# A change to a kernel

A Trainium2 kernel in raw Bass. Each change is traced through the code before it is run; then its result is given, and at the end why.

## The inputs

From the reference program:

~~~python
kernel_name = 'mk_adaln_d2_jaxref_r8_3db664'
~~~

The reference program's inputs, by name, type and shape:

~~~text
L0_attn_x: float32 [32, 256, 128]
L0_attn_Wq: float32 [128, 128]
L0_attn_Wk: float32 [32, 128]
L0_attn_Wv: float32 [32, 128]
L0_attn_Wo: float32 [128, 128]
L0_attn_E: float32 [255, 8]
L0_ffn_Wg: float32 [16, 128]
L0_ffn_W1: float32 [16, 128, 128]
L0_ffn_b1: float32 [16, 128]
L0_ffn_W2: float32 [16, 128, 128]
L0_ffn_b2: float32 [16, 128]
L0_ffn_W3: float32 [16, 128, 128]
L0_ffn_b3: float32 [16, 128]
L0_c: float32 [32, 128]
L0_wmod: float32 [128, 768]
L1_attn_W_in: float32 [512, 128]
L1_attn_conv_w: float32 [256, 1, 4]
L1_attn_conv_b: float32 [256]
L1_attn_W_x: float32 [40, 256]
L1_attn_W_dt: float32 [256, 8]
L1_attn_b_dt: float32 [256]
L1_attn_A_log: float32 [256, 16]
L1_attn_D_param: float32 [256]
L1_attn_W_out: float32 [128, 256]
L1_ffn_weight: float32 [128, 128]
L1_ffn_aux_weight1: float32 [128, 128]
L1_ffn_aux_weight2: float32 [128, 128]
L1_ffn_bias: float32 [128]
L1_c: float32 [32, 128]
L1_wmod: float32 [128, 768]
~~~

## The kernel

This version passes the check below. Parts that the changes do not touch are left out, as marked.

~~~python
from contextlib import ExitStack
import concourse.bass as bass
from concourse import mybir
F32 = mybir.dt.float32
BF16 = mybir.dt.bfloat16
I32 = mybir.dt.int32
ALU = mybir.AluOpType
ACT = mybir.ActivationFunctionType
AX_X = mybir.AxisListType.X
P = 128
B, T, D = 32, 256, 128
PAIRS = B // 2
TOK = 2 * T
TILES = TOK // P
EPS = 1e-5
H, G, HD = 16, 4, 8
QB = 8
NB = T // QB
KROWS = G * HD
QROWS = KROWS + QB * HD
MAX_POS = 128
CHUNKS = 2 * NB // 2
GROUPS = 4
CPG = CHUNKS // GROUPS
BPG = 2 * CPG
PIECES = 4
NE, NG, TOPK, TOPG, ROUTE_SCALE = 16, 4, 4, 2, 2.5
# ... lines 28 to 42 stand in the diff
    ("ffn_w_t", (P, D)), ("ffn_a1", (P, D)), ("ffn_a2", (P, D)), ("ffn_b", (P, 1)),
# ... lines 44 to 50 stand in the diff
        def sb(name, shape, dt=F32):
            return ctx.enter_context(nc.sbuf_tensor(name, shape, dt))
        def sem(name):
            s = ctx.enter_context(nc.semaphore(name))
            sems.append(s)
            return s
        bank = [ctx.enter_context(nc.psum_tensor(f"bank{k}", [P, 512], F32)) for k in range(8)]
        wq_rep = sb("wq_rep", [P, H, QROWS])
        wk_t = sb("wk_t", [P, KROWS])
        wv_t = sb("wv_t", [P, P])
        wo_x = sb("wo_x", [P, G, D])
        wg_t = sb("wg_t", [P, P])
        w1_t = sb("w1_t", [P, NE, P])
        w3_t = sb("w3_t", [P, NE, P])
# ... lines 65 to 71 stand in the diff
        wx_bc = sb("wx_bc", [P, NH, SROWS])
        w_dtx = sb("w_dtx", [P, NH, DI])
        b_dt = sb("b_dt", [P, NH])
        neg_a = sb("neg_a", [P, NH * NS])
        d_par = sb("d_par", [P, NH])
        wout_t = sb("wout_t", [P, NH, D])
        ffn_w = sb("ffn_w", [P, D])
        ffn_b = sb("ffn_b", [P, 1])
        ident = sb("ident", [P, P])
# ... lines 81 to 84 left out
        sel_n = sb("sel_n", [SROWS, 32, P], BF16)
# ... lines 86 to 108 left out
        y_a = sb("y_a", [P, TOK])
# ... lines 110 to 117 left out
        h_b = sb("h_b", [P, TOK])
        y_b = sb("y_b", [P, TOK])
        xn_b = y_b[:, :].rearrange("p (t d) -> p t d", t=TILES)
        st_f = sb("st_f", [P, TILES, 6])
        mv_f = sb("mv_f", [P, TILES, 2])
        sd_f = sb("sd_f", [P, TILES])
        rstd_f = sb("rstd_f", [P, TILES])
        nw_f = sb("nw_f", [P, TILES])
        h_f = sb("h_f", [P, TOK])
        dg = h_f[:, :].rearrange("p (i c) -> p i c", i=BPG)
# ... lines 128 to 133 stand in the diff
        equal = sb("equal", [P, TILES, NE])
        prefix = sb("prefix", [P, TILES, NE])
        top8 = sb("top8", [P, TILES, 8])
        few = sb("few", [P, TILES])
        gmax = sb("gmax", [P, TILES, NG])
# ... lines 139 to 146 stand in the diff
        dt_s = sb("dt_s", [P, NH, TOK])
        dt_x = sb("dt_x", [P, NH, TOK])
# ... lines 149 to 158 stand in the diff
        act_t = cut(CONV + 1024, 1024).rearrange("p (h t) -> p h t", h=NH)
        act_z = cut(CONV + 2048, 1024).rearrange("p (h t) -> p h t", h=NH)
        gz_t = cut(CONV + 3072, 1024).rearrange("p (h t) -> p h t", h=NH)
        sp_e = acc
        sp_l = act_t
        sp_u = act_z
        sp_r = gz_t
        bc_rest = cut(5120, 512)
        da = [cut(k * 1024, 1024).rearrange("p (h t) -> p h t", h=NH) for k in range(2)]
        ring = [cut(2048 + k * 1024, 1024).rearrange("p (h t) -> p h t", h=NH) for k in range(3)]
        spare = probs_t[:, :, :, :].rearrange("p k i c -> p (k i c)")
        ring += [spare[:, k * 1024:(k + 1) * 1024].rearrange("p (h t) -> p h t", h=NH) for k in range(RING - 3)]
        c_s = [cut(5120 + k * 512, 512) for k in range(2)] + [spare[:, 3072 + k * 512:3584 + k * 512] for k in range(2)]
        loaded_late = ctx.enter_context(nc.semaphore("loaded_late"))
        loaded = sem("loaded")
        cleared = sem("cleared")
        g0 = sem("g0")
        s_silu = sem("s_silu")
        s_mod = sem("s_mod")
        s_modv = sem("s_modv")
        s_nega = sem("s_nega")
        s_dtx = sem("s_dtx")
        s_m1 = sem("s_m1")
        s_m1c = sem("s_m1c")
        s_wc = sem("s_wc")
# ... lines 184 to 209 left out
        with nc.Block() as block:
            @block.sync
            def _(sp):
                for name, dst in loads:
                    sp.dma_start(dst, dram[name]).then_inc(loaded, 16)
# ... lines 215 to 220 left out
            def _(pe):
# ... lines 222 to 230 left out
                nc.tensor.matmul(bank[3][:, 0:D], ffn_a1, ffn_w_t, start=True, stop=True).then_inc(s_m1, 1)
                pe.wait_ge(s_m1c, 1)
                nc.tensor.matmul(bank[4][:, 0:D], ffn_m1, ffn_a2, start=True, stop=True).then_inc(s_wc, 1)
            @block.scalar
            def _(act):
                act.wait_ge(loaded, LOADED)
                nc.scalar.activation(c_silu, c_t, ACT.Silu).then_inc(s_silu, 1)
                nc.scalar.activation(neg_a[:, :], neg_a[:, :], ACT.Exp).then_inc(s_nega, 1)
                act.wait_ge(s_dtx, 1)
                for k in range(NH):
                    nc.scalar.activation(w_dtx[:, k, :], bank[1 + k][:, 0:DI], ACT.Copy)
                act.wait_ge(s_m1, 1)
                nc.scalar.activation(ffn_m1, bank[3][:, 0:D], ACT.Copy).then_inc(s_m1c, 1)
                act.wait_ge(s_wc, 1)
                nc.scalar.activation(ffn_w[:, :], bank[4][:, 0:D], ACT.Copy)
# ... lines 246 to 252 stand in the diff
                dve.wait_ge(s_mod, 1)
                n = 0
                for m in range(12):
                    src = bank[0][:, m * B:(m + 1) * B]
                    if m % 6 in (SA, SB):
                        nc.vector.tensor_copy(mod[:, m, :], src)
                    elif m % 6 in (CA, CB):
                        nc.vector.tensor_scalar(mod[:, m, :], src, 1.0, None, ALU.add)
                    else:
                        nc.vector.tensor_scalar(sgn, src, 0.0, 2.0, ALU.is_ge, ALU.mult).then_inc(s_modv, 1)
                        nc.vector.tensor_scalar(mod[:, m, :], src, -1.0, None, ALU.mult).then_inc(s_modv, 1)
# ... lines 264 to 269 left out
                        nc.vector.scalar_tensor_tensor(mod[:, m, :], sgn, -1.0, mod[:, m, :], ALU.add, ALU.mult).then_inc(s_modv, 1)
                        n += 1
                        dve.wait_ge(s_modv, n)
        xa_in, xr_in = sem("xa_in"), sem("xr_in")
        ke_in = [sem(f"ke_in{q}") for q in range(PIECES)]
        a_st, a_mv, a_sd, a_rstd, a_xn, a_tr, a_h = (sem("a_" + n) for n in ("st", "mv", "sd", "rstd", "xn", "tr", "h"))
        b_st, b_mv, b_sd, b_rstd, b_xn, b_tr, b_h = (sem("b_" + n) for n in ("st", "mv", "sd", "rstd", "xn", "tr", "h"))
        a_k, a_kc, a_v, a_vc, a_q, a_qm = (sem("a_" + n) for n in ("k", "kc", "v", "vc", "q", "qm"))
# ... lines 278 to 286 stand in the diff
        s_dtp, s_spr, s_sp1, s_sp2, s_sp3, s_spv, s_dt = (sem("s_" + n) for n in ("dtp", "spr", "sp1", "sp2", "sp3", "spv", "dt"))
        s_bb, s_cb, s_da, s_cs, s_dbx, s_h, s_hc, s_hs, s_late, s_y, s_g, s_yv = (
            sem("s_" + n) for n in ("bb", "cb", "da", "cs", "dbx", "h", "hc", "hs", "late", "y", "g", "yv"))
        a_nw, n_nw, f_nw = sem("a_nw"), sem("n_nw"), sem("f_nw")
        n_st, n_mv, n_sd, n_rstd, n_xn, n_tr, n_h = (sem("n_" + n) for n in ("st", "mv", "sd", "rstd", "xn", "tr", "h"))
        s_hl, s_yl, f_o, f_y, f_back, f_x3, f_m, f_t, f_g, f_x, o_out = (
            sem(n) for n in ("s_hl", "s_yl", "f_o", "f_y", "f_back", "f_x3", "f_m", "f_t", "f_g", "f_x", "o_out"))
        f_st, f_mv, f_sd, f_rstd, f_xn, f_tr, f_h = (sem("f_" + n) for n in ("st", "mv", "sd", "rstd", "xn", "tr", "h"))
        numbers = sorted(s.num for s in sems)
        assert numbers == list(range(numbers[0], numbers[0] + len(sems)))
        def clear_semaphores():
            with nc.Block() as block:
                @block.sync
                def _(sp):
                    sp.sem_clear(range(numbers[0], numbers[-1] + 1))
# ... lines 302 to 308 left out
        LN_F = dict(nw=nw_f, s_nw=f_nw, st=st_f, mv=mv_f, sd=sd_f, rstd=rstd_f, xn=xn_f, h=h_f, s_st=f_st, s_mv=f_mv, s_sd=f_sd,
# ... lines 310 to 314 left out
        def tile(ap, t):
            return ap[:, t * P:(t + 1) * P]
# ... lines 317 to 324 left out
        def ln_std_scalar(act, L):
            act.wait_ge(L["s_mv"], 1)
            nc.scalar.activation(L["sd"][:, :], L["mv"][:, :, 1], ACT.Sqrt, bias=eps_c[:, :]).then_inc(L["s_sd"], 1)
# ... lines 328 to 330 left out
        def ln_root_gpsimd(pool, L):
            v, y, t, n = L["sd"][:, :], L["rstd"][:, :], L["nw"][:, :], 2
            pool.wait_ge(L["s_mv"], 1)
            nc.gpsimd.tensor_scalar(v, L["mv"][:, :, 1], EPS, None, ALU.add).then_inc(L["s_nw"], 1)
            pool.wait_ge(L["s_nw"], 1)
            nc.gpsimd.tensor_scalar(y.bitcast(I32), v.bitcast(I32), -0.5, float(ROOT_SEED), ALU.mult, ALU.add).then_inc(L["s_nw"], 1)
            for k in range(ROOT_STEPS):
                pool.wait_ge(L["s_nw"], n)
                nc.gpsimd.tensor_tensor(t, v, y, ALU.mult).then_inc(L["s_nw"], 1)
                pool.wait_ge(L["s_nw"], n + 1)
                nc.gpsimd.tensor_tensor(t, t, y, ALU.mult).then_inc(L["s_nw"], 1)
                pool.wait_ge(L["s_nw"], n + 2)
                nc.gpsimd.tensor_scalar(t, t, -0.5, 1.5, ALU.mult, ALU.add).then_inc(L["s_nw"], 1)
                pool.wait_ge(L["s_nw"], n + 3)
                nc.gpsimd.tensor_tensor(y, y, t, ALU.mult).then_inc(L["s_rstd"] if k == ROOT_STEPS - 1 else L["s_nw"], 1)
                n += 4
# ... lines 347 to 357 left out
        def ln_out_scalar(act, L, p, shift, scale, src):
            act.wait_ge(L["s_tr"], 1)
            for b in range(2):
                last = nc.scalar.activation(half(L["h"], b), half(src, b), ACT.Identity, bias=scale_of(shift, p, b),
                                            scale=scale_of(scale, p, b))
# ... lines 363 to 382 left out
        def a_keys_scalar(act, after_scores):
# ... lines 384 to 387 left out
            nc.scalar.activation(k_t[:, :], bank[7][0:KROWS, :], ACT.Copy).then_inc(a_kc, 1)
        def a_values_in_scalar(act):
            act.wait_ge(a_v, 1)
            nc.scalar.activation(v_s[:, :, :], tokens(bank[7])[:, :, 0:KROWS], ACT.Copy).then_inc(a_vc, 1)
        def a_spread_sync(sp, b, q):
            n = NB // PIECES
            sp.dma_start(ke[0:KROWS, q * n:(q + 1) * n, :],
                         half(k_t, b).unsqueeze(1).broadcast_to([KROWS, n, T])).then_inc(ke_in[q], 16)
# ... lines 396 to 415 left out
        def a_query_vector(dve, u):
# ... lines 417 to 419 left out
            nc.vector.tensor_tensor(q_st[:, NB * b:NB * (b + 1), h:h + 2, :],
                                    query_bank(u)[0:QROWS, :].rearrange("p (h i a) -> p i h a", h=2, a=QB), m, ALU.mult).then_inc(a_qm, 1)
# ... lines 422 to 426 left out
        def a_chunk_tensor(pe, c, after_f):
            if c < CHUNKS:
                b, i0 = c // (CHUNKS // 2), 2 * (c % (CHUNKS // 2))
                if b:
                    pe.wait_ge(ke_in[i0 // (NB // PIECES)], 16)
# ... lines 432 to 437 left out
                last.then_inc(a_s, 1)
# ... lines 439 to 472 left out
        def a_max_vector(dve, c):
            if c < CHUNKS:
                dve.wait_ge(a_s, c + 1)
                nc.vector.tensor_reduce(nmax[:, 2 * c:2 * c + 2], bank[c % 2][:, :].rearrange("p (k t) -> p k t", k=2),
                                        AX_X, ALU.max, negate=True).then_inc(a_max, 1)
        def a_chunk_vector(dve, c):
            g = group_at(c, VALUES)
            if g is not None:
# ... lines 481 to 486 left out
                nc.vector.tensor_tensor(dg[:, :, :], rinv[:, cols].unsqueeze(2).broadcast_to([P, BPG, G * QB]),
                                        mask_d[:, :].unsqueeze(1).broadcast_to([P, BPG, G * QB]), ALU.mult).then_inc(a_dg, 1)
            g = group_at(c, SCALED)
            if g is not None:
                dve.wait_ge(a_r, g + 1)
                cols = slice(BPG * g, BPG * (g + 1))
                nc.vector.tensor_tensor(ao[:, cols, :, :].rearrange("p i g a -> p (i g a)"), ao_raw[:, :], inverse_bank(g)[:, :],
                                        ALU.mult).then_inc(a_on, 1)
        def a_chunk_scalar(act, c, after_f):
            k = c - 2
            if 0 <= k < CHUNKS:
                if k and k % CPG == 0:
                    act.wait_ge(a_pv, k // CPG)
                elif k == 0 and after_f:
                    act.wait_ge(s_hl, LATE + 1)
                act.wait_ge(a_t, k + 1)
                i0 = 2 * (k % CPG)
                nc.scalar.activation(probs_t[:, :, i0:i0 + 2, :].rearrange("p k i c -> p k (i c)"),
                                     bank[2][:, :].rearrange("p (k c) -> p k c", k=2), ACT.Copy).then_inc(a_tc, 1)
            if c < CHUNKS:
# ... lines 507 to 509 left out
                for k in range(2):
                    i = 2 * c + k
                    last = nc.scalar.activation(probs[:, c % 2, k, :], bank[c % 2][:, k * T:(k + 1) * T], ACT.Exp,
                                                bias=nmax[:, i:i + 1], accum_out=rsum[:, i:i + 1])
                last.then_inc(a_exp, 1)
            g = group_at(c, VALUES)
            if g is not None:
# ... lines 517 to 519 left out
                nc.scalar.activation(ao_raw[:, :], bank[3][:, :], ACT.Copy).then_inc(a_ao, 1)
# ... lines 521 to 534 left out
        def a_end_vector(dve, with_b):
            dve.wait_ge(a_back, 1)
            dve.wait_ge(xr_in, 16)
            if with_b:
                dve.wait_ge(b_x, 1)
            nc.vector.tensor_tensor(x1[:, :, :], x_res[:, :, :], tokens(bank[7]), ALU.add).then_inc(a_res, 1)
        def m_logits_tensor(pe):
            pe.wait_ge(b_h, 1)
            for t in range(TILES):
                last = nc.tensor.matmul(tile(bank[7], t), tile(h_b, t), wg_t[:, :], start=True, stop=True)
            last.then_inc(m_logit, 1)
        def m_logits_scalar(act):
            act.wait_ge(m_logit, 1)
            nc.scalar.activation(gate[:, :, :], tokens(bank[7])[:, :, 0:NE], ACT.Exp, scale=-1.0).then_inc(m_exp, 1)
# ... lines 549 to 556 stand in the diff
            if keep is not None:
                last = nc.scalar.activation(keep[0:SROWS, :], src[0:SROWS, :], ACT.Copy)
            last.then_inc(s_cp, 1)
        def split_first_vector(dve, src, parts, rest, s_cp, s_rest):
            dve.wait_ge(s_cp, 1)
            nc.vector.tensor_tensor(rest[0:SROWS, :], src[0:SROWS, :], parts[:, :], ALU.subtract).then_inc(s_rest, 1)
        def split_next_scalar(act, parts, rest, s_rest, s_mid):
            act.wait_ge(s_rest, 1)
            for k in range(1, PARTS):
                last = nc.scalar.activation(parts[32 * k:32 * k + 32, :], rest[32 * k:32 * k + 32, :], ACT.Copy)
            last.then_inc(s_mid, 1)
        def split_last_vector(dve, parts, rest, s_mid, s_done):
            dve.wait_ge(s_mid, 1)
            nc.vector.tensor_tensor(parts[64:96, :], rest[64:96, :], parts[64:96, :], ALU.subtract).then_inc(s_done, 1)
        ROUTE_STEPS = 21
        def m_route_vector(dve, k):
            if k == 0:
                dve.wait_ge(m_exp, 1)
            else:
                dve.wait_ge(m_ch, k)
# ... lines 577 to 581 left out
            few_e = few[:, :].unsqueeze(2).broadcast_to([P, TILES, NE])
            if k == 0:
                nc.vector.tensor_scalar(gate[:, :, :], gate[:, :, :], 1.0, None, ALU.add).then_inc(m_ch, 1)
            elif k == 1:
                nc.vector.reciprocal(score[:, :, :], gate[:, :, :]).then_inc(m_ch, 1)
            elif k == 2:
                nc.vector.tensor_reduce(gmax[:, :, :], score[:, :, :].rearrange("p t (g k) -> p t g k", g=NG), AX_X,
                                        ALU.max).then_inc(m_ch, 1)
            elif k == 3:
                nc.vector.tensor_tensor(beats[:, :, :, :], other, own, ALU.is_gt)
                nc.vector.tensor_tensor(ties[:, :, :, :], other, own, ALU.is_equal).then_inc(m_ch, 1)
            elif k == 4:
                nc.vector.tensor_tensor(ties[:, :, :, :].rearrange(flat_g), ties[:, :, :, :].rearrange(flat_g),
                                        tie[:, :].unsqueeze(1).broadcast_to([P, TILES, NG * NG]), ALU.mult).then_inc(m_ch, 1)
            elif k == 5:
                nc.vector.tensor_tensor(beats[:, :, :, :], beats[:, :, :, :], ties[:, :, :, :], ALU.add).then_inc(m_ch, 1)
            elif k == 6:
                nc.vector.tensor_reduce(grank[:, :, :], beats[:, :, :, :], AX_X, ALU.add).then_inc(m_ch, 1)
            elif k == 7:
                nc.vector.tensor_scalar(grank[:, :, :], grank[:, :, :], TOPG - 0.5, None, ALU.is_lt).then_inc(m_ch, 1)
            elif k == 8:
                nc.vector.tensor_tensor(masked[:, :, :].rearrange(flat_e, g=NG), score[:, :, :].rearrange(flat_e, g=NG), open_,
                                        ALU.mult).then_inc(m_ch, 1)
            elif k == 9:
                nc.vector.scalar_tensor_tensor(masked[:, :, :].rearrange(flat_e, g=NG), open_, -1.0,
                                               masked[:, :, :].rearrange(flat_e, g=NG), ALU.add, ALU.add).then_inc(m_ch, 1)
            elif k == 10:
                for t in range(TILES):
                    last = nc.vector.max(top8[:, t, :], masked[:, t, :])
                last.then_inc(m_ch, 1)
            elif k == 11:
                nc.vector.tensor_tensor(picked[:, :, :], masked[:, :, :], fourth, ALU.is_gt)
                nc.vector.tensor_tensor(equal[:, :, :], masked[:, :, :], fourth, ALU.is_equal).then_inc(m_ch, 1)
            elif k == 12:
                for t in range(TILES):
                    nc.vector.tensor_tensor_scan(prefix[:, t, :], equal[:, t, :], zero64[:, :], 0.0, ALU.add, ALU.add)
                nc.vector.tensor_reduce(few[:, :], picked[:, :, :], AX_X, ALU.add).then_inc(m_ch, 1)
            elif k == 13:
                nc.vector.tensor_tensor(prefix[:, :, :], prefix[:, :, :], few_e, ALU.add).then_inc(m_ch, 1)
            elif k == 14:
                nc.vector.scalar_tensor_tensor(equal[:, :, :], prefix[:, :, :], TOPK + 0.5, equal[:, :, :], ALU.is_lt,
                                               ALU.mult).then_inc(m_ch, 1)
            elif k == 15:
                nc.vector.tensor_tensor(picked[:, :, :], picked[:, :, :], equal[:, :, :], ALU.add).then_inc(m_ch, 1)
            elif k == 16:
                nc.vector.tensor_tensor(picked[:, :, :], picked[:, :, :], score[:, :, :], ALU.mult).then_inc(m_ch, 1)
            elif k == 17:
                nc.vector.tensor_reduce(few[:, :], picked[:, :, :], AX_X, ALU.add).then_inc(m_ch, 1)
            elif k == 18:
                nc.vector.reciprocal(few[:, :], few[:, :]).then_inc(m_ch, 1)
# ... lines 632 to 680 stand in the diff
        def m_back_tensor(pe):
            pe.wait_ge(b_y, 1)
            back_tensor(y_b, bank[4], b_back)
        def m_end_vector(dve, after_f):
            dve.wait_ge(b_back, 1)
            if after_f:
                dve.wait_ge(o_out, 16)
            nc.vector.tensor_tensor(x_b[:, :, :], x1[:, :, :], tokens(bank[4]), ALU.add).then_inc(b_x, 1)
            dve.wait_ge(b_x, 1)
            ln_stats_vector(dve, LN_S, x_b)
        def s_in_tensor(pe, part):
            pe.wait_ge(n_h, 1)
            for k in (0, 1) if part == 0 else (2, 3):
                nc.tensor.matmul(bank[4 + k][:, :], win_t[:, k * P:(k + 1) * P], h_b[:, :], start=True, stop=True).then_inc(s_xz, 1)
        def s_z_scalar(act, h):
            act.wait_ge(s_xz, NH + h + 1)
            nc.scalar.activation(gz_t[:, h, :], bank[6 + h][:, :], ACT.Tanh, scale=0.5).then_inc(s_z, 1)
        def s_conv_vector(dve, h, part):
            a, x = (ap.rearrange("p (b t) -> p b t", b=2) for ap in (acc[:, h, :], bank[4 + h][:, :]))
            if part == 0:
                dve.wait_ge(s_xz, h + 1)
                nc.vector.tensor_scalar(a, x, conv_w[:, h, KC - 1:KC], None, ALU.mult).then_inc(s_cv, 1)
            for back in (1,) if part == 0 else range(2, KC):
                dve.wait_ge(s_cv, KC * h + back)
                nc.vector.scalar_tensor_tensor(a[:, :, back:], x[:, :, 0:T - back], conv_w[:, h, KC - 1 - back:KC - back],
                                               a[:, :, back:], ALU.mult, ALU.add).then_inc(s_cv, 1)
        def s_conv_scalar(act, h):
            act.wait_ge(s_cv, KC * (h + 1))
            nc.scalar.activation(act_t[:, h, :], acc[:, h, :], ACT.Tanh, bias=conv_b[:, h:h + 1], scale=0.5).then_inc(s_ct, 1)
        def s_half_vector(dve, h):
            dve.wait_ge(s_cv, KC * (h + 1))
            nc.vector.tensor_scalar(act_z[:, h, :], acc[:, h, :], 0.5, conv_b[:, h:h + 1], ALU.mult, ALU.add).then_inc(s_cz, 1)
        def s_gate_vector(dve, h):
            dve.wait_ge(s_cz, h + 1)
            dve.wait_ge(s_ct, h + 1)
            nc.vector.scalar_tensor_tensor(x_conv[:, h, :], act_t[:, h, :], 1.0, act_z[:, h, :], ALU.add, ALU.mult).then_inc(s_xc, 1)
        def s_zgate_vector(dve, h):
            dve.wait_ge(s_z, h + 1)
            nc.vector.scalar_tensor_tensor(z_gate[:, h, :], gz_t[:, h, :], 1.0, bank[6 + h][:, :], ALU.add, ALU.mult).then_inc(s_zg, 1)
# ... lines 720 to 733 left out
        def s_step_scalar(act, h):
            act.wait_ge(s_dtp, h + 1)
            nc.scalar.activation(sp_e[:, h, :], bank[5 + h][:, :], ACT.Abs, bias=b_dt[:, h:h + 1]).then_inc(s_sp1, 1)
        def s_relu_vector(dve, h):
# ... lines 738 to 740 left out
            nc.vector.tensor_scalar(sp_r[:, h, :], bank[5 + h][:, :], b_dt[:, h:h + 1], 0.0, ALU.add, ALU.max).then_inc(s_spr, 1)
        def s_exp_scalar(act):
            act.wait_ge(s_sp1, NH)
            nc.scalar.activation(sp_e[:, :, :], sp_e[:, :, :], ACT.Exp, scale=-1.0).then_inc(s_sp2, 1)
        def s_log_scalar(act):
            act.wait_ge(s_sp2, 1)
            nc.scalar.activation(sp_l[:, :, :], sp_e[:, :, :], ACT.Ln, bias=1.0).then_inc(s_sp3, 1)
        def s_step_vector(dve, k):
            if k == 0:
                dve.wait_ge(s_sp2, 1)
                nc.vector.tensor_scalar(sp_u[:, :, :], sp_e[:, :, :], 1.0, None, ALU.add).then_inc(s_spv, 1)
# ... lines 752 to 759 left out
            else:
                dve.wait_ge(s_spv, 3)
                dve.wait_ge(s_sp3, 1)
                nc.vector.tensor_tensor(dt_s[:, :, :], sp_r[:, :, :], sp_l[:, :, :], ALU.add).then_inc(s_dt, 1)
                dve.wait_ge(s_dt, 1)
                nc.vector.tensor_tensor(dt_x[:, :, :], dt_s[:, :, :], x_conv[:, :, :], ALU.mult).then_inc(s_dt, 1)
# ... lines 766 to 769 left out
        def s_b_tensor(pe, n):
# ... lines 771 to 774 left out
            nc.tensor.matmul(b_bank(n)[:, :], sel_n[:, n, :], bc_parts[:, :], start=True, stop=True).then_inc(s_bb, 1)
        def s_c_tensor(pe, n):
# ... lines 777 to 781 left out
            nc.tensor.matmul(bank[5][:, :], sel_n[:, NS + n, :], bc_parts[:, :], start=True, stop=True).then_inc(s_cb, 1)
# ... lines 783 to 788 left out
        def s_sum_tensor(pe, k, with_scores):
            if k == 0 and with_scores:
                pe.wait_ge(a_ao, GROUPS)
            if k == PAIRS_N - 1:
                pe.wait_ge(s_hl, LATE + 1)
# ... lines 794 to 812 left out
        def s_c_scalar(act, n):
# ... lines 814 to 816 left out
            nc.scalar.activation(c_s[n % len(c_s)], bank[5][:, :], ACT.Copy).then_inc(s_cs, 1)
        def s_input_vector(dve, n, with_scores):
# ... lines 819 to 828 left out
            nc.vector.tensor_tensor(ring[n % RING], dt_x[:, :, :], b_bank(n)[:, :].unsqueeze(1).broadcast_to([P, NH, TOK]),
                                    ALU.mult).then_inc(s_dbx, 1)
        def s_scan_vector(dve, n):
# ... lines 832 to 837 left out
            nc.vector.tensor_tensor_scan(r, da[n % 2].rearrange("p h t -> p (h t)"), r, 0.0, ALU.mult,
                                         ALU.add).then_inc(s_h if n < NS - LATE else s_late, 1)
        def s_read_gpsimd(pool, n):
            late = n - (NS - LATE)
            if late < 0:
                pool.wait_ge(s_h, n + 1)
                pool.wait_ge(s_cs, n + 1)
            else:
                pool.wait_ge(s_late, late + 1)
            r = ring[n % RING]
            nc.gpsimd.tensor_tensor(r, r, c_s[n % len(c_s)].unsqueeze(1).broadcast_to([P, NH, TOK]),
                                    ALU.mult).then_inc(s_hc if late < 0 else s_hl, 1)
            if n % 2 and n // 2 in ADDED:
                if late < 0:
                    pool.wait_ge(s_hc, n + 1)
                else:
                    pool.wait_ge(s_hl, late + 1)
                nc.gpsimd.tensor_tensor(ring[(n - 1) % RING], ring[(n - 1) % RING], r, ALU.add).then_inc(s_hs if late < 0 else s_hl, 1)
        def s_end_vector(dve, h):
            dve.wait_ge(s_yl, 1)
            nc.vector.scalar_tensor_tensor(z_gate[:, h, :], z_gate[:, h, :], 0.5, bank[2 + h][:, :], ALU.mult, ALU.mult).then_inc(s_g, 1)
            dve.wait_ge(s_g, h + 1)
            nc.vector.scalar_tensor_tensor(z_gate[:, h, :], x_conv[:, h, :], d_par[:, h:h + 1], z_gate[:, h, :],
                                           ALU.mult, ALU.add).then_inc(s_yv, 1)
# ... lines 862 to 872 left out
        def f_res_vector(dve):
            dve.wait_ge(f_back, 1)
            nc.vector.tensor_tensor(x_b[:, :, :], x_b[:, :, :], tokens(bank[3]), ALU.add).then_inc(f_x3, 1)
            dve.wait_ge(f_x3, 1)
            ln_stats_vector(dve, LN_F, x_b)
        def f_mix_tensor(pe):
            pe.wait_ge(f_h, 1)
            nc.tensor.matmul(bank[3][:, :], ffn_w[:, :], h_f[:, :], start=True, stop=True).then_inc(f_m, 1)
        def f_mix_scalar(act):
            act.wait_ge(f_m, 1)
            nc.scalar.activation(y_f[:, :], bank[3][:, :], ACT.Tanh, bias=ffn_b[:, :]).then_inc(f_t, 1)
# ... lines 884 to 891 left out
        def f_end_vector(dve):
            dve.wait_ge(f_back, 2)
            nc.vector.tensor_tensor(x_b[:, :, :], x_b[:, :, :], tokens(bank[3]), ALU.add).then_inc(f_x, 1)
# ... lines 895 to 1026 left out
        SPLIT0 = ROUTE0 + -(-ROUTE_STEPS // ROUTE_IN)
# ... lines 1028 to 1044 left out
        def start_scalar(act, n, ps, pn):
            if ps is not None and n < len(TAIL):
                a_chunk_scalar(act, TAIL[n], False)
            if pn is not None and n == 1:
                a_values_in_scalar(act)
            if ps is not None:
                if n == BESIDE["end"]:
                    a_end_scalar(act, ps)
                if n == BESIDE["add"]:
                    ln_std_scalar(act, LN_B)
                if n == BESIDE["turned"]:
                    ln_out_scalar(act, LN_B, ps, SB, CB, bank[7])
# ... lines 1057 to 1065 stand in the diff
                    a_chunk_vector(dve, TAIL[n])
                if n == BESIDE["add"]:
                    a_end_vector(dve, pb is not None)
                    dve.wait_ge(a_res, 1)
                    ln_stats_vector(dve, LN_B, x1)
# ... lines 1071 to 1080 stand in the diff
                m_route_vector(dve, k)
        def turn(ps, pn, pb, pf, further_loads=()):
            slots = range(SLOTS)
            scan = range(NS if ps is not None or pb is not None or pn is not None else 0)
            with nc.Block() as block:
                @block.sync
                def _(sp):
                    if pn is not None:
                        sp.dma_start(x_a[:, :, :], x_pair(pn)).then_inc(xa_in, 16)
                    for name, dst in further_loads:
# ... lines 1091 to 1101 stand in the diff
                        if ps is not None:
                            sp.wait_ge(a_s, CHUNKS)
# ... lines 1104 to 1109 stand in the diff
                    if pf is not None:
# ... lines 1111 to 1120 stand in the diff
                        ln_root_gpsimd(pool, LN_S)
                    if pb is not None:
                        for n in range(NS - LATE):
                            s_read_gpsimd(pool, n)
                @block.tensor
                def _(pe):
                    if pb is not None:
                        m_up_tensor(pe, 0)
                    for slot in slots:
# ... lines 1130 to 1138 stand in the diff
                        if ps is not None and chunk_of(slot) is not None:
                            a_chunk_tensor(pe, chunk_of(slot), pf is not None)
                        if pb is not None and slot < NE:
                            m_expert_tensor(pe, slot)
                    for n in scan:
                        if pn is not None and n < LONE:
                            a_query_tensor(pe, n, ps is not None)
                        if n == 0:
                            if pb is not None:
                                s_b_tensor(pe, 1)
                            start_tensor(pe, 0, ps, pn)
                        if pb is not None and n + 2 < NS:
# ... lines 1151 to 1217 left out
        with nc.Block() as block:
            @block.sync
            def _(sp):
                sp.wait_ge(loaded_late, LOADED_LATE)
# ... lines 1222 to 1228 left out
def kernel(**inputs):
# ... lines 1230 to 1232 left out
    f = {k: np.asarray(v) for k, v in inputs.items()}
    one = np.float32
    def cols(w):
        return w.transpose(2, 0, 1).reshape(w.shape[2], -1)
    def halves(w):
        return w.reshape(NH, P, -1).transpose(1, 0, 2).reshape(P, -1)
    wq = f["L0_attn_Wq"].reshape(H, HD, D)
    wo = f["L0_attn_Wo"].reshape(D, G, H // G, HD)
    wo_x = np.zeros((H // G, G, HD, G, D), one)
    for g in range(G):
        wo_x[:, g, :, g, :] = wo[:, g].transpose(1, 2, 0)
# ... lines 1244 to 1250 stand in the diff
    mask_q = np.zeros((QROWS, G, QB), one)
    for r in rows:
        if r < KROWS:
            mask_q[r, r // HD, :] = (1.0 / HD) ** 0.5
        else:
            mask_q[r, :, (r - KROWS) // HD] = (1.0 / HD) ** 0.5
    ha = np.arange(P)
    mask_d = ((ha[:, None] // QB // (H // G) == np.arange(G * QB)[None, :] // QB)
              & (ha[:, None] % QB == np.arange(G * QB)[None, :] % QB)).astype(one)
    sel_r = (ha[:, None] // QB % (H // G) == np.arange(P)[None, :] // 32).astype(one)
    j = np.arange(NG)
    tie = np.tile((j[None, :] < j[:, None]).astype(one).reshape(1, -1), (P, 1))
    bf16 = mybir.dt.np(BF16)
    sel_n = np.repeat((np.arange(SROWS)[:, None] % 32 == np.arange(32)[None, :]), P, axis=1).astype(bf16)
    arrays = {
        "x": f["L0_attn_x"], "wq_rep": np.tile(wq.transpose(2, 0, 1), (1, 1, QROWS // HD)), "wk_t": f["L0_attn_Wk"].T,
        "wv_t": np.tile(f["L0_attn_Wv"].T, (1, P // KROWS)), "wo_x": wo_x, "e_shift": e_shift,
        "wg_t": np.tile(f["L0_ffn_Wg"].T, (1, P // NE)), "w1_t": cols(f["L0_ffn_W1"]), "w3_t": cols(f["L0_ffn_W3"]),
        "w2_t": cols(f["L0_ffn_W2"]), "b1_c": f["L0_ffn_b1"].T, "b3_c": f["L0_ffn_b3"].T, "b2_r": b2,
        "c_t": np.concatenate([f["L0_c"].T, f["L1_c"].T], 1), "wmod": np.concatenate([f["L0_wmod"], f["L1_wmod"]], 1),
        "win_t": f["L1_attn_W_in"].T, "conv_w": halves(f["L1_attn_conv_w"][:, 0, :]), "conv_b": halves(f["L1_attn_conv_b"][:, None]),
        "wx_bc": halves(np.tile(w_x[DTR:].T, (1, PARTS))), "wx_dt": w_x[:DTR], "wdt_t": f["L1_attn_W_dt"].T,
        "b_dt": halves(f["L1_attn_b_dt"][:, None]), "a_log": halves(f["L1_attn_A_log"]), "d_par": halves(f["L1_attn_D_param"][:, None]),
        "wout_t": halves(f["L1_attn_W_out"].T), "ffn_w_t": f["L1_ffn_weight"].T, "ffn_a1": f["L1_ffn_aux_weight1"],
        "ffn_a2": f["L1_ffn_aux_weight2"], "ffn_b": f["L1_ffn_bias"][:, None], "ident": np.eye(P, dtype=one),
        "mask_q": mask_q, "mask_d": mask_d, "sel_r": sel_r, "tie": tie, "sel_n": sel_n,
    }
    nc = bacc.Bacc("TRN2", target_bir_lowering=False, num_devices=1)
    dram, given = {}, {}
    for name, shape in IN_SHAPES:
        v = np.ascontiguousarray(arrays[name].reshape(shape))
# ... lines 1282 to 1287 stand in the diff
~~~

## The check

Each version is built for the chip and then run in the instruction-level simulator with its race detector on. The run must end, and the outputs must be finite and agree with the reference within bounds. A version can fail by a data race, a semaphore race, a deadlock, NaN or inf, wrong values, a read of memory that it has not written, or a refusal by the build. The simulator fills memory that was never written with NaN and refuses most reads of bytes that still belong to an earlier tile.

## Change 1, to the kernel above

~~~diff
--- before.py
+++ after.py
@@ -28,15 +28,17 @@
 DI, NH, NS, DTR, KC = 256, 2, 16, 8, 4
 PARTS = 3
 SROWS = PARTS * 32
+WROWS = 32
 LATE = 2
 RING = 6
+WB = 3
 ROOT_SEED = 0x5F3759DF
 ROOT_STEPS = 3
 SA, CA, GA, SB, CB, GB = range(6)
 IN_SHAPES = [
     ("x", (PAIRS, TOK, D)), ("wq_rep", (P, H * QROWS)), ("wk_t", (P, KROWS)), ("wv_t", (P, P)),
     ("wo_x", (P, G * D)), ("e_shift", (QB * HD, NB * T)), ("wg_t", (P, P)), ("w1_t", (P, NE * P)),
-    ("w3_t", (P, NE * P)), ("w2_t", (P, NE * P)), ("b1_c", (P, NE)), ("b3_c", (P, NE)), ("b2_r", (SROWS, D)),
+    ("w3_t", (P, NE * P)), ("w2_t", (P, NE * P)), ("b1_c", (P, NE)), ("b3_c", (P, NE)), ("b2_r", (WROWS, D)),
     ("c_t", (P, 2 * B)), ("wmod", (P, 2 * 6 * D)), ("win_t", (P, 2 * DI)), ("conv_w", (P, NH * KC)),
     ("conv_b", (P, NH)), ("wx_bc", (P, NH * SROWS)), ("wx_dt", (DTR, DI)), ("wdt_t", (DTR, DI)),
     ("b_dt", (P, NH)), ("a_log", (P, NH * NS)), ("d_par", (P, NH)), ("wout_t", (P, NH * D)),
@@ -44,7 +46,7 @@
     ("ident", (P, P)), ("mask_q", (QROWS, G * QB)), ("mask_d", (P, G * QB)), ("sel_r", (P, P)),
     ("tie", (P, NG * NG)), ("sel_n", (SROWS, 32 * P)),
 ]
-def build(nc, dram, out):
+def build(nc, dram, out, w_rows_d):
     ctx = ExitStack()
     with ctx:
         sems = []
@@ -65,7 +67,8 @@
         w2_t = sb("w2_t", [P, NE, P])
         b1_c = sb("b1_c", [P, NE])
         b3_c = sb("b3_c", [P, NE])
-        b2_r = sb("b2_r", [SROWS, D])
+        b1_h = sb("b1_h", [P, NE])
+        b2_r = sb("b2_r", [WROWS, D])
         win_t = sb("win_t", [P, 2 * DI])
         conv_w = sb("conv_w", [P, NH, KC])
         conv_b = sb("conv_b", [P, NH])
@@ -128,6 +131,8 @@
         y_f = sb("y_f", [P, TOK])
         xn_f = y_f[:, :].rearrange("p (t d) -> p t d", t=TILES)
         gate = sb("gate", [P, TILES, NE])
+        w_bc = [sb("w_bc0", [P, TOK])[:, :], y_b[:, :], y_a[:, :]]
+        w_half = h_f[0:WROWS, :]
         score = sb("score", [P, TILES, NE])
         masked = sb("masked", [P, TILES, NE])
         picked = sb("picked", [P, TILES, NE])
@@ -139,8 +144,7 @@
         beats = sb("beats", [P, TILES, NG, NG])
         ties = sb("ties", [P, TILES, NG, NG])
         grank = sb("grank", [P, TILES, NG])
-        we96 = sb("we96", [P, TILES, SROWS])
-        w_parts = sb("w_parts", [SROWS, TOK], BF16)
+        we96 = sb("we96", [P, TILES, WROWS])
         bc_parts = sb("bc_parts", [SROWS, TOK], BF16)
         x_conv = sb("x_conv", [P, NH, TOK])
         z_gate = sb("z_gate", [P, NH, TOK])
@@ -149,10 +153,8 @@
         work = sb("work", [P, 6 * 1024])
         def cut(lo, n):
             return work[:, lo:lo + n]
-        th = [cut(2048 + k * 512, 512) for k in range(2)]
         zh = [cut(5120 + k * 512, 512) for k in range(2)]
-        uh = [cut(3072 + k * 512, 512) for k in range(2)]
-        w_rest = h_f[:, :]
+        uh = [cut(2048 + k * 512, 512) for k in range(2)]
         w_rows = ao_raw[:, :]
         CONV = 512
         acc = cut(CONV, 1024).rearrange("p (h t) -> p h t", h=NH)
@@ -246,7 +248,7 @@
             @block.vector
             def _(dve):
                 dve.wait_ge(loaded, LOADED)
-                nc.vector.tensor_scalar(b1_c[:, :], b1_c[:, :], 0.5, None, ALU.mult)
+                nc.vector.tensor_scalar(b1_h[:, :], b1_c[:, :], 0.5, None, ALU.mult)
                 nc.vector.tensor_scalar(conv_b[:, :], conv_b[:, :], 0.5, None, ALU.mult)
                 dve.wait_ge(s_nega, 1)
                 nc.vector.tensor_scalar(neg_a[:, :], neg_a[:, :], -1.0, None, ALU.mult)
@@ -278,9 +280,9 @@
         a_s, a_max, a_exp, a_t, a_tc, a_pv, a_ao, a_inv, a_dg, a_r, a_on = (
             sem("a_" + n) for n in ("s", "max", "exp", "t", "tc", "pv", "ao", "inv", "dg", "r", "on"))
         a_wo, a_y, a_back, a_res = (sem("a_" + n) for n in ("wo", "y", "back", "res"))
-        m_logit, m_exp, m_ch, m_wt, m_cp, m_rest, m_mid, m_parts = (
-            sem("m_" + n) for n in ("logit", "exp", "ch", "wt", "cp", "rest", "mid", "parts"))
-        m_h1, m_h3, m_wb, m_tz, m_u, m_a, m_b, m_hh, m_w2 = (sem("m_" + n) for n in ("h1", "h3", "wb", "tz", "u", "a", "b", "hh", "w2"))
+        m_logit, m_exp, m_ch, m_wt, m_cp, m_out = (sem("m_" + n) for n in ("logit", "exp", "ch", "wt", "cp", "out"))
+        m_h1, m_h3, m_u, m_t, m_g, m_a, m_hh, m_w2 = (sem("m_" + n) for n in ("h1", "h3", "u", "t", "g", "a", "hh", "w2"))
+        m_in = [sem(f"m_in{k}") for k in range(WB)]
         b_y, b_back, b_x = sem("b_y"), sem("b_back"), sem("b_x")
         s_xz, s_z, s_zg, s_cv, s_cz, s_ct, s_xc, s_bc, s_bcc, s_bcr, s_bcm, s_bcp = (
             sem("s_" + n) for n in ("xz", "z", "zg", "cv", "cz", "ct", "xc", "bc", "bcc", "bcr", "bcm", "bcp"))
@@ -549,8 +551,24 @@
         def m_route_tensor(pe):
             pe.wait_ge(m_ch, ROUTE_STEPS)
             for t in range(TILES):
-                last = nc.tensor.transpose(tile(bank[7], t)[0:SROWS, :], we96[:, t, :], ident[:, :])
+                last = nc.tensor.transpose(tile(bank[7], t)[0:WROWS, :], we96[:, t, :], ident[:, :])
             last.then_inc(m_wt, 1)
+        def m_rows_scalar(act):
+            act.wait_ge(m_wt, 1)
+            nc.scalar.activation(w_half, bank[7][0:WROWS, :], ACT.Copy, scale=0.5)
+            nc.scalar.activation(w_rows[0:WROWS, :], bank[7][0:WROWS, :], ACT.Copy).then_inc(m_cp, 1)
+        def m_store_sync(sp, with_b):
+            sp.wait_ge(m_cp, 1)
+            sp.dma_start(w_rows_d, w_half[0:NE, :]).then_inc(m_out, 16)
+            sp.wait_ge(m_out, 16)
+            for e in range(WB):
+                m_fetch_sync(sp, e)
+            for e in range(WB):
+                sp.wait_ge(m_in[e], 16 * (1 + (len(range(WB + e, NE, WB)) if with_b else 0)))
+        def m_fetch_sync(sp, e):
+            if e >= WB:
+                sp.wait_ge(m_g, e - WB + 1)
+            sp.dma_start(w_bc[e % WB], w_rows_d[e:e + 1, :].broadcast_to([P, TOK])).then_inc(m_in[e % WB], 16)
         def split_first_scalar(act, src, keep, parts, ready, s_cp):
             act.wait_ge(ready, 1)
             last = nc.scalar.activation(parts[:, :], src[0:SROWS, :], ACT.Copy)
@@ -632,49 +650,46 @@
             elif k == 19:
                 nc.vector.tensor_scalar(few[:, :], few[:, :], ROUTE_SCALE, None, ALU.mult).then_inc(m_ch, 1)
             else:
-                for part in range(PARTS):
-                    last = nc.vector.tensor_tensor(we96[:, :, 32 * part:32 * part + NE], picked[:, :, :], few_e, ALU.mult)
-                last.then_inc(m_ch, 1)
+                nc.vector.tensor_tensor(we96[:, :, 0:NE], picked[:, :, :], few_e, ALU.mult).then_inc(m_ch, 1)
+        def gate_bank(e):
+            return bank[4 if e % 2 == 0 else 6]
         def m_up_tensor(pe, e):
+            if e >= 2:
+                pe.wait_ge(m_hh, e - 1)
+            nc.tensor.matmul(gate_bank(e)[:, :], w1_t[:, e, :], h_b[:, :], start=True, stop=True).then_inc(m_h1, 1)
             if e:
-                pe.wait_ge(m_tz, e)
-            nc.tensor.matmul(bank[4][:, :], w1_t[:, e, :], h_b[:, :], start=True, stop=True).then_inc(m_h1, 1)
-            if e:
-                pe.wait_ge(m_u, e)
+                pe.wait_ge(m_a, e)
             nc.tensor.matmul(bank[5][:, :], w3_t[:, e, :], h_b[:, :], start=True, stop=True).then_inc(m_h3, 1)
         def m_down_tensor(pe, e):
             pe.wait_ge(m_hh, e + 1)
             nc.tensor.matmul(bank[7][:, :], w2_t[:, e, :], zh[e % 2], start=False, stop=(e == NE - 1)).then_inc(m_w2, 1)
-        def m_weight_tensor(pe, e):
-            if e == 0:
-                nc.tensor.matmul(bank[7][:, :], b2_r[:, :], w_rows[0:SROWS, :], start=True, stop=False)
-            else:
-                pe.wait_ge(m_hh, e)
-            nc.tensor.matmul(bank[6][:, :], sel_n[:, e, :], w_parts[:, :], start=True, stop=True).then_inc(m_wb, 1)
+        def m_bias_tensor(pe):
+            nc.tensor.matmul(bank[7][:, :], b2_r[:, :], w_rows[0:WROWS, :], start=True, stop=False)
         def m_expert_tensor(pe, e):
+            if e + 1 < NE:
+                m_up_tensor(pe, e + 1)
             if e:
                 m_down_tensor(pe, e - 1)
-            if e + 1 < NE:
-                m_up_tensor(pe, e + 1)
         def m_expert_scalar(act, e):
-            act.wait_ge(m_h1, e + 1)
-            if e >= 2:
-                act.wait_ge(m_w2, e - 1)
-            nc.scalar.activation(th[e % 2], bank[4][:, :], ACT.Tanh, bias=b1_c[:, e:e + 1], scale=0.5)
-            nc.scalar.activation(zh[e % 2], bank[4][:, :], ACT.Identity, bias=b1_c[:, e:e + 1], scale=0.5).then_inc(m_tz, 1)
             act.wait_ge(m_h3, e + 1)
             if e >= 2:
-                act.wait_ge(m_b, e - 1)
+                act.wait_ge(m_a, e - 1)
             nc.scalar.activation(uh[e % 2], bank[5][:, :], ACT.Identity, bias=b3_c[:, e:e + 1]).then_inc(m_u, 1)
+            act.wait_ge(m_u, e + 1)
+            nc.scalar.activation(bank[5][:, :], gate_bank(e)[:, :], ACT.Tanh, bias=b1_h[:, e:e + 1], scale=0.5).then_inc(m_t, 1)
+        def m_expert_gpsimd(pool, e):
+            pool.wait_ge(m_u, e + 1)
+            if e >= WB:
+                pool.wait_ge(m_in[e % WB], 16 * (e // WB))
+            nc.gpsimd.tensor_tensor(uh[e % 2], uh[e % 2], w_bc[e % WB], ALU.mult).then_inc(m_g, 1)
         def m_expert_vector(dve, e):
-            dve.wait_ge(m_tz, e + 1)
-            nc.vector.scalar_tensor_tensor(zh[e % 2], th[e % 2], 1.0, zh[e % 2], ALU.add, ALU.mult).then_inc(m_a, 1)
-            dve.wait_ge(m_u, e + 1)
+            dve.wait_ge(m_t, e + 1)
+            dve.wait_ge(m_g, e + 1)
+            if e >= 2:
+                dve.wait_ge(m_w2, e - 1)
+            nc.vector.scalar_tensor_tensor(zh[e % 2], bank[5][:, :], 1.0, uh[e % 2], ALU.add, ALU.mult).then_inc(m_a, 1)
             dve.wait_ge(m_a, e + 1)
-            nc.vector.tensor_tensor(zh[e % 2], zh[e % 2], uh[e % 2], ALU.mult).then_inc(m_b, 1)
-            dve.wait_ge(m_wb, e + 1)
-            dve.wait_ge(m_b, e + 1)
-            nc.vector.tensor_tensor(zh[e % 2], zh[e % 2], bank[6][:, :], ALU.mult).then_inc(m_hh, 1)
+            nc.vector.scalar_tensor_tensor(zh[e % 2], gate_bank(e)[:, :], b1_c[:, e:e + 1], zh[e % 2], ALU.add, ALU.mult).then_inc(m_hh, 1)
         def m_end_scalar(act, p):
             act.wait_ge(m_w2, NE)
             gate_scalar(bank[7], y_b, p, GB, b_y)
@@ -1057,9 +1072,7 @@
                 if n == BESIDE["logits"]:
                     m_logits_scalar(act)
                 if n == SPLIT0:
-                    split_first_scalar(act, bank[7], w_rows, w_parts, m_wt, m_cp)
-                if n == SPLIT0 + 2:
-                    split_next_scalar(act, w_parts, w_rest, m_rest, m_mid)
+                    m_rows_scalar(act)
         def start_vector(dve, n, ps, pb):
             if ps is not None:
                 if n < len(TAIL):
@@ -1071,10 +1084,6 @@
                 if n == BESIDE["norm"]:
                     ln_inverse_vector(dve, LN_B)
                     ln_norm_vector(dve, LN_B, x1)
-                if n == SPLIT0 + 1:
-                    split_first_vector(dve, bank[7], w_parts, w_rest, m_cp, m_rest)
-                if n == SPLIT0 + 2:
-                    split_last_vector(dve, w_parts, w_rest, m_mid, m_parts)
         def route_vector(dve, n, part):
             k = ROUTE_IN * (n - ROUTE0) + part
             if 0 <= k < ROUTE_STEPS:
@@ -1091,11 +1100,20 @@
                         sp.dma_start(dst, dram[name]).then_inc(loaded_late, 16)
                     if ps is not None:
                         sp.dma_start(x_res[:, :, :], x_pair(ps)).then_inc(xr_in, 16)
+                    if pb is not None:
+                        for e in range(WB, 10):
+                            m_fetch_sync(sp, e)
+                    if ps is not None:
+                        sp.wait_ge(a_s, CHUNKS // 2 // PIECES)
+                        a_spread_sync(sp, 1, 0)
+                    if pb is not None:
+                        for e in range(10, NE):
+                            m_fetch_sync(sp, e)
                     if pf is not None:
                         sp.wait_ge(f_x, 1)
                         sp.dma_start(out[pf].rearrange("(t q) d -> q t d", q=P), x_b[:, :, :]).then_inc(o_out, 16)
                     if ps is not None:
-                        for q in range(PIECES):
+                        for q in range(1, PIECES):
                             sp.wait_ge(a_s, CHUNKS // 2 // PIECES * (q + 1))
                             a_spread_sync(sp, 1, q)
                     if pn is not None:
@@ -1104,6 +1122,8 @@
                         sp.wait_ge(a_kc, 1)
                         for q in range(PIECES):
                             a_spread_sync(sp, 0, q)
+                    if ps is not None:
+                        m_store_sync(sp, pb is not None)
                     for q in range(PIECES):
                         if ps is not None or pn is not None:
                             sp.wait_ge(ke_in[q], 16 if ps is None or pn is None else 32)
@@ -1111,10 +1131,13 @@
                         sp.wait_ge(o_out, 16)
                 @block.gpsimd
                 def _(pool):
-                    if pf is not None:
-                        for n in range(NS - LATE, NS):
-                            s_read_gpsimd(pool, n)
-                        ln_root_gpsimd(pool, LN_F)
+                    for slot in range(NE):
+                        if pf is not None and slot in (1, 2):
+                            s_read_gpsimd(pool, NS - LATE + slot - 1)
+                        if pb is not None:
+                            m_expert_gpsimd(pool, slot)
+                        if pf is not None and slot == 8:
+                            ln_root_gpsimd(pool, LN_F)
                     if pn is not None:
                         ln_root_gpsimd(pool, LN_A)
                     if pb is not None:
@@ -1130,9 +1153,9 @@
                         if pf is not None:
                             projection_tensor(pe, slot)
                         if pb is not None:
-                            if slot < NE:
-                                m_weight_tensor(pe, slot)
-                            else:
+                            if slot == 0:
+                                m_bias_tensor(pe)
+                            if slot >= NE:
                                 prepare_tensor(pe, slot - PREP0, pn is not None)
                         if pn is not None:
                             next_tensor(pe, slot - PREP0, pb is not None)
@@ -1244,7 +1267,7 @@
     i, a, k = np.arange(NB), np.arange(QB), np.arange(T)
     dist = np.clip(QB * i[None, :, None] + a[:, None, None] - k[None, None, :], 1 - MAX_POS, MAX_POS - 1) + MAX_POS - 1
     e_shift = f["L0_attn_E"][dist].transpose(0, 3, 1, 2)
-    b2 = np.zeros((SROWS, D), one)
+    b2 = np.zeros((WROWS, D), one)
     b2[:NE] = f["L0_ffn_b2"]
     w_x = f["L1_attn_W_x"]
     rows = np.arange(QROWS)
@@ -1282,6 +1305,7 @@
         given[f"in_{name}"] = v
         dram[name] = nc.dram_tensor(f"in_{name}", shape, BF16 if name == "sel_n" else F32, kind="ExternalInput").ap()
     out = nc.dram_tensor("out", (PAIRS, TOK, D), F32, kind="ExternalOutput").ap()
-    build(nc, dram, out)
+    w_rows_d = nc.dram_tensor("w_rows_d", (NE, TOK), F32, kind="Internal").ap()
+    build(nc, dram, out, w_rows_d)
     r = run(nc, [given], core_ids=[0])
     return r.results[0]["out"].reshape(B, T, D)
~~~

### Trace

1. The hunks in order.
   - Constants: `WROWS = 32`, `WB = 3`; `b2_r` becomes (32, D).
   - `build` gains `w_rows_d`.
   - SBUF: `b1_h` is new, `w_bc` is one new buffer plus `y_b` and `y_a`, and `w_half` is `h_f[0:32]`. `we96` shrinks to 32 columns, and `w_parts`, `th` and `w_rest` go. `uh` moves to `work` 2048..3071.
   - Setup: half the bias goes to `b1_h`; `b1_c` stays whole.
   - Semaphores: `m_rest`, `m_mid`, `m_parts`, `m_wb`, `m_tz`, `m_b` go; `m_out`, `m_t`, `m_g`, `m_in[0..2]` come.
   - Routing: a 32-row transpose, then `m_rows_scalar`, `m_store_sync`, `m_fetch_sync`.
   - Experts: gate banks 4/6, bank 5 shared by the up product and tanh, a multiply on GpSimd, and two VectorE products.
   - Start phase: split steps replaced by `m_rows_scalar`.
   - Sync queue: fetches inserted, spread piece 0 moved earlier, store at the end.
   - GpSimd queue: late reads at slots 1 and 2, the LN_F root after expert 8.
   - Tensor queue: bias matmul at slot 0. Host: `b2` with 32 rows and an internal DRAM tensor.

2. Arithmetic. The row copy has `scale=0.5`, so GpSimd gives (u + b3)·w/2. Tanh takes `bias=b1_h`, `scale=0.5`, so it is tanh((g+b1)/2). VectorE forms (tanh+1)·that, then (g + b1)·that. This is silu(g+b1)·(u+b3)·w. `b1_c` is no longer halved, so the second product has the whole bias. The bias matmul uses `w_rows`, copied without the half, against `b2_r`. The formula holds.

3. Do rows 16..31 matter? The last route step writes `we96[:, :, 0:NE]`; columns 16..31 must come from an earlier clear, whose line is left out. `b2[:NE]` leaves their products zero if the bytes are finite. The store takes only `w_half[0:NE, :]`. Nothing printed contradicts the clear.

4. PSUM, e = 0, 1, 2, 15. `gate_bank` gives 4, 6, 4, 6. `m_up_tensor(2)` waits `m_hh` 1, so VectorE has finished expert 0's last read of bank 4; for e=15 it waits `m_hh` 14, expert 13's read of bank 6. Bank 5 for e=1 waits `m_a` 1, the read of expert 0's tanh. ScalarE waits `m_h3`, copies bank 5 to `uh`, waits `m_u`, then overwrites bank 5. Only then does `m_t` let VectorE read. `m_h1` has no ScalarE wait now, but matmuls complete in program order, as the Trainium skill says under TensorE, so `m_h3` covers the gate product. No two engines meet in a bank.

5. Operands. Each VectorE instruction has one PSUM tensor: bank 5 with `uh`, then the gate bank with `zh`. ScalarE's write to bank 5 is fp32. GpSimd touches only `uh` and `w_bc`, both SBUF. The Trainium skill's PSUM page allows one PSUM tensor input on VectorE and none on GpSimd; all legal.

6. `uh` and `zh`. ScalarE at e=2 waits `m_a` 1, so `uh[0]` has been read by VectorE, which had waited for GpSimd through `m_g`. VectorE at e=2 waits `m_w2` 1, the down matmul of expert 0, before rewriting `zh[0]`; at e=15 it waits 14, which covers expert 13. The in-place second product waits `m_a` e+1. Ordered.

7. Can the pipeline lock? PE at slot e issues up(e+1), needing `m_hh` e and `m_a` e+1, then down(e-1). VectorE expert e needs `m_w2` e-1, that is down(e-2), issued in slot e-1. At slot 2, up(3) needs expert 2's first product, which needs down(0) from slot 1. No cycle; at slot 15 only down(14) remains, as before.

8. Fetch counts. Expert 3 waits `m_in[0]` 16, expert 6 waits 32, expert 15 waits 80. Fetch 6 follows `m_g` 4, so expert 3 has already waited for fetch 3 and consumed it: one DMA in flight per semaphore. Residues 1 and 2 have four fetches, 64. The store adds one more each: 96, 80, 80. The final wait asks 16·(1+5) = 96 for residue 0 and 16·(1+4) = 80 for the others. Without pb it asks 16. No early meeting.

9. Store fetches have no `m_g` wait. Could they overwrite expert 15's operand? They follow `m_cp`, which follows the logits, LN_B and `a_res`; with pb that waits `b_x`, from `m_end_vector`, after all `m_w2`, hence all `m_g`. The DRAM row write lies behind the same chain, after fetch 15's read, and `m_out` 16 precedes the new reads. The row write and broadcast are ordered.

10. The aliases. `y_b` as `xn_b` is turned before `m_logits_tensor`, so `m_cp` is later; in the next turn `m_end_scalar` writes `y_b` after `m_w2` 16. `y_a`: the attention back product precedes `a_res`. If `xn_a` lies there (its line is left out), the LN_A root now follows expert 15 on the pool queue, and VectorE has `m_g` waits of its own. `w_half` on `h_f` replaces `w_rest` on `h_f`; the earlier `dg` readers on PE precede `m_wt`. The sync queue ends by waiting for the three fetches, so the next turn's experts 0..2 read full data.

11. `work` overlap with pf. Late reads use `ring[14 % 6]`, that is `ring[2]` at 4096..5119, and `ring[3]` in `spare`; `c_s[2]` and `c_s[3]` are in `spare`. `uh` is 2048..3071 and `zh` 5120..6143. Disjoint.

12. The late reads now stand behind experts 0 and 1. Does anything they release stand ahead of those experts? Expert 1 needs `m_u` 2, up(1) at PE slot 0, and ScalarE's slot 1. `a_chunk_scalar` asks `s_hl` `LATE + 1` at chunk 2; if chunks go one per slot, that is slot 2, after expert 1 has been fed. `s_sum_tensor` also asks it; the slot is in left-out `projection_tensor`. At slot 0 it would block up(1) and lock; at slot 1 or later it would not. Likewise the users of the LN_F root after expert 8 must not stand ahead of what expert 8 needs. The printed lines leave this open and show no cycle.

13. Sync order. Fetch 9 waits `m_g` 7, then piece 0 waits `a_s` 4, then fetches 10..15 wait up to `m_g` 13. Pieces 1..3 follow, needed from chunk 20. Whether chunk 20 falls after expert 12 depends on the left-out `chunk_of`; with a chunk per slot it does. The early piece 0 serves chunk 16. `o_out` still precedes `m_end_vector` without a cycle.

14. Semaphores and space. Six names leave and six come (`m_out`, `m_t`, `m_g`, three `m_in`), so the count stays level and all go through `sem`. SBUF growth is about 64 bytes: 2048 + 64 in, 1024 + 1024 out.

15. Weighing. No printed line gives a race or a wrong value. The residual risk is a queue lock from the moved late reads or spreads. The riskiest new access is the unguarded store fetch into `w_bc`, closed by `sp.wait_ge(m_cp, 1)` through `b_x`. The forecast is a pass.

Verdict before the run: it passes the check (chance of passing: 77 in 100).

### Result

The version passed the check. It also gave the right result on a Trainium2 chip.

## Why change 1 passed

A near version deadlocked:

~~~text
DeadlockException: Deadlock detected!
simulate(): machine quiescent with 37 timeline(s) still parked — deadlock:
  core 0 I-3241: parked on SemWait { wait: SyncWait { sync_type: semaphore, id: 138, ant_name: Some("a_s"), wait_mode: sem_ge_imm, wait_value: Some(16), wait_reg: None }, receive_overhead_ns: 0 }
  core 0 I-3380: parked on SemWait { wait: SyncWait { sync_type: semaphore, id: 208, ant_name: Some("n_mv"), wait_mode: sem_ge_imm, wait_value: Some(1), wait_reg: None }, receive_overhead_ns: 35 }
[cut]
~~~

From that version to this one:

~~~diff
--- before.py
+++ after.py
@@ -1110,11 +1110,11 @@
                         for e in range(10, NE):
                             m_fetch_sync(sp, e)
+                    if pf is not None:
+                        sp.wait_ge(f_x, 1)
+                        sp.dma_start(out[pf].rearrange("(t q) d -> q t d", q=P), x_b[:, :, :]).then_inc(o_out, 16)
                     if ps is not None:
                         for q in range(1, PIECES):
                             sp.wait_ge(a_s, CHUNKS // 2 // PIECES * (q + 1))
                             a_spread_sync(sp, 1, q)
-                    if pf is not None:
-                        sp.wait_ge(f_x, 1)
-                        sp.dma_start(out[pf].rearrange("(t q) d -> q t d", q=P), x_b[:, :, :]).then_inc(o_out, 16)
                     if pn is not None:
                         if ps is not None:
~~~

The place that could most easily have locked is the sync queue, which issues in order. With `CHUNKS` = 32, `CHUNKS // 2 // PIECES * (q + 1)` is 4, 8, 12, 16. Of the four spread pieces, this change takes only piece 0 (`a_s` 4) ahead of the output store; the store, behind `sp.wait_ge(f_x, 1)`, still stands before `for q in range(1, PIECES)`.

The near version put pieces 1 to 3 first. Its message parks I-3241 on `a_s` 16 and names no engine; `a_max_vector` for chunk 15 asks the same value. Read with the diff, it is the sync wait of q = 3, so 8 and 12 had been met. The store behind it is never issued and `o_out` stays short of 16. `m_end_vector` has `dve.wait_ge(o_out, 16)` before the `x_b` write and the LN_S statistics, so `n_mv` never rises: I-3380 waits for it. The cycle may close on the VectorE queue, where `m_end_vector` waits `o_out` ahead of `a_max_vector` calls on which the scores that would bring `a_s` to 16 depend; the cut message and left-out slot lines do not show that link.

In the passing order the store waits behind `a_s` 4 and fetches needing at most `m_g` 13. The latter precedes `m_w2` 16, and so the residual step. The rule comes from the code, with the message as evidence: no wait that depends on `m_end_vector` may stand ahead of the store that releases it.

The trace in hindsight. Step 13 decided it, but only partly. It kept "`o_out` still precedes `m_end_vector` without a cycle" without asking what would happen if the later `a_s` waits stood before the store. Step 15 rightly left a queue lock from the moved spreads as the residual risk, which is the kind of failure the near version shows; it ranked the `w_bc` fetch only as the riskiest new access.

The 96, 80, 80 totals, the six semaphores each way and the 64 bytes all hold. Steps 3, 10, 12 and 13 rested partly on left-out lines. The pass settles the lock doubts of 12 and 13 for this build. Step 13's "with a chunk per slot" was a condition it could not check, and the near run's unmet `a_s` 16 makes it doubtful.

To carry over. When waits and DMAs are reordered on one in-order issuing queue, check for each store whose completion another engine awaits that no wait ahead of it depends on that engine's next step.
